# A change to a kernel

A Trainium2 kernel in raw Bass. Each change is traced through the code before it is run; then its result is given, and at the end why.

## The inputs

The reference program's inputs, by name, type and shape:

~~~text
x: float32 [12500, 96]
src: int32 [400000]
dst: int32 [400000]
edge_attr_16: float32 [400000, 16]
L0_gnn_W1: float32 [96, 96]
L0_gnn_att_src1: float32 [96]
L0_gnn_att_dst1: float32 [96]
L0_gnn_b1: float32 [96]
L0_gnn_W2: float32 [96, 96]
L0_gnn_att_src2: float32 [96]
L0_gnn_att_dst2: float32 [96]
L0_gnn_b2: float32 [96]
L0_gnn_gn_weight: float32 [96]
L0_gnn_gn_bias: float32 [96]
L0_gnn_gn_mean_scale: float32 [96]
~~~

## The kernel

This version passes the check below. Parts that the changes do not touch are left out, as marked.

~~~python
from contextlib import ExitStack
import concourse.bass as bass
from concourse import mybir
P = 128
C = 96
BLOCK = 125
BPW = 4
WIN = BLOCK * BPW
ROW = C + 3
SUMS = C + 2
STATE = C + 3
SLOPE_ATT = 0.2
# ... lines 13 to 17 left out
CT = 25
# ... lines 19 to 21 left out
W = 64
CE = CT * P
# ... lines 24 to 36 left out
HI = 50
KN = 2 * HI
CODE = JW * HI
SW = 32
# ... lines 41 to 44 left out
DW = 256
DB = 5
DCAP = DW * DB
DLOW = DCAP - 128
DMAX = DCAP + 64
# ... lines 50 to 54 left out
PAIRS = KN // 2
# ... lines 56 to 60 left out
I32 = mybir.dt.int32
BF16 = mybir.dt.bfloat16
U8 = mybir.dt.uint8
AX = mybir.AxisListType.X
# ... lines 65 to 67 left out
    def start(self, ins):
        ins.then_inc(self.sem, 1)
        self.n += 1
    def settle(self):
        self.eng.wait_ge(self.sem, self.turn + self.n)
    def link(self, ins):
        self.start(ins)
        self.settle()
# ... lines 76 to 82 left out
def gat_kernel(nc, x, src, dst, W1, as1, ad1, b1, W2, as2, ad2, b2, gn_w, gn_b, gn_ms, out):
    N = x.shape[0]
    E = src.shape[0]
    NW = N // WIN
    TILES = E // P
    NCH = TILES // CT
    NG = NCH * GROUPS
    assert N % WIN == 0 and E % P == 0 and x.shape[1] == C
    assert TILES % CT == 0 and NCH <= P
    FIRST_TAIL = HEAD_CHUNKS - 1
    TAIL_CHUNKS = NCH - FIRST_TAIL
# ... lines 94 to 96 left out
    assert NT <= COL_TILES and COL_TILES == COL_GROUPS * BLOCK and NB < NCH
    assert N == BLOCK * KN and BUILT >= HEAD_CHUNKS * CE and TAIL_CHUNKS >= RING + DB * BLOCK_TURNS
    def chunks_of(l):
        return NCH if l == 0 else TAIL_CHUNKS
    def first_of(l):
        return 0 if l == 0 else FIRST_TAIL
    with ExitStack() as ctx:
# ... lines 104 to 112 left out
        dst_pad = dram("dst_pad", [E + 2], I32)
        counts_d = dram("counts_d", [BLOCK, (DMAX + SW) * KN // 4])
        BXW = BPW * C
        acc = sb("acc", [P, N + W])
# ... lines 117 to 126 left out
        minus = sb("minus", [P, 2], I32)
# ... lines 128 to 137 left out
        first_i = sb("first_i", [P, NG], I32)
        first_f = sb("first_f", [P, NG])
        first_all = sb("first_all", [P, NG])
        viol = sb("viol", [P, 4])
        flag = sb("flag", [P, 1], I32)
        head_big = sb("head_big", [P, 1])
        flag_two = sb("flag_two", [P, 1], I32)
        head_viol = sb("head_viol", [1, 8])
        node_a = sb("node_a", [P, 2, KN])
# ... lines 147 to 149 left out
        offs = sb("offs", [1, RING, 16], I32)
        masked = sb("masked", [P, 3])
        t_int = sb("t_int", [P, RING, 4, P], I32)
# ... lines 153 to 159 left out
        arena = sb("arena", [P, 2 * CE])
        row_v, row_next = arena[:, 0:CE], arena[:, CE:2 * CE]
        fr = sb("fr", [P, 4])
        c_idx = sb("c_idx", [P, RING, CT], I32)
# ... lines 164 to 172 left out
        g_src = sb("g_src", [P, 1], I32)
        g_dst = sb("g_dst", [P, 1], I32)
        g_dstrow = sb("g_dstrow", [P, P], I32)
        g_sidx = sb("g_sidx", [P, 1], I32)
# ... lines 177 to 203 left out
        last_i = last_i.bitcast(I32)
        bins, oh_lo, oh_code, junk_b = parts(arena, 2 * SW * KN // 4, 2 * HALF * CODE // 2, 2 * HALF * CODE // 2, SW * KN // 4)
        bulk = parts(arena[:, 2 * SW * KN // 4:], *([COL_GROUPS * P] * 4))
        bulk_i = [bulk[k].bitcast(I32) for k in range(2)]
# ... lines 208 to 212 left out
        iota_wide_i = arena[:, 0:CODE].bitcast(I32)
        t_first, t_last, iota_wide, bases, carries = parts(spare, COL_TILES, COL_TILES, CODE, NB + 1, NB + 1)
        t_first, t_last, bases, carries = t_first.bitcast(I32), t_last.bitcast(I32), bases.bitcast(I32), carries.bitcast(I32)
# ... lines 216 to 223 left out
        counts = arena.bitcast(U8).rearrange("p (d k) -> p k d", k=KN)
# ... lines 225 to 247 left out
        pad_written firsts_in first_row first_spread check_in check_done centred square_used edges_done flag_psum flag_ready
        wt_psum wt_copied square_made var_ready std_ready acc_clear
# ... lines 250 to 252 left out
        prep_in prep_made turned idx_ready dl_ready expanded onehot_turned onehot_copied awin_split own_psum own_ready
        v_col v_turned local_ready ends_turned chains_ready chains_turned m_ready m_turned
        scored factor_ready scaled summed added
        tiles_in zero_filled flag_two_ready
# ... lines 257 to 268 left out
        either = [[sem(f"layer_{l}_{k}") for k in range(21)] for l in range(2)]
# ... lines 270 to 273 left out
        def since(eng, sem_, value):
            if not isinstance(value, int) or value > 0:
                eng.wait_ge(s[sem_] if isinstance(sem_, str) else sem_, value)
# ... lines 277 to 297 left out
        def over_first(eng, turn, chain=None, per_round=0):
# ... lines 299 to 308 left out
            for c in range(rounds * RING, NCH):
# ... lines 310 to 339 left out
                general(l)
        def window_starts(engine, c):
            _, starts = nc.values_load_multi_w_load_instructions(
                first_i[0:1, bass.ds(c * GROUPS, GROUPS)], engines=(engine,), min_val=0, max_val=N - 1,
                skip_runtime_bounds_check_because="the flag sends targets outside of the nodes and wider spans to the general path")
            return starts
        def of_window(ap, w):
            return ap[bass.ds(w * WIN, WIN), :].rearrange("(p b) c -> p b c", b=BPW)
        def cols(w):
            return bass.ds(w * WIN, WIN)
        x_loads = [(w, min(X_LOAD, NW - w)) for w in range(0, NW, X_LOAD)]
        block = ctx.enter_context(nc.Block())
        @block.sync
        def _(sp):
            def passed():
                sp.sem_inc(s["sp_passed"], 1)
            for k, (w, n) in enumerate(x_loads):
                sp.dma_start(big[0:BLOCK, w * BXW:(w + n) * BXW].rearrange("p (w c) -> p w c", c=BXW),
                             x[w * WIN:(w + n) * WIN, :].rearrange("(w p b) c -> p w (b c)", p=BLOCK, b=BPW)).then_inc(x_loaded[k], 16)
            def column(ap):
                return ap.rearrange("(c a) -> c a", a=1)
            for to, of in ((wraw[0:C, 0, :], W1), (wraw[0:C, 1, :], W2),
                           (avec[0:C, 0:1], column(as1)), (avec[0:C, 1:2], column(ad1)),
                           (avec[0:C, 2:3], column(as2)), (avec[0:C, 3:4], column(ad2)),
                           (gn[0:C, 0:1], column(b1)), (gn[0:C, 1:2], column(b2)),
                           (gn[0:C, 2:3], column(gn_w)), (gn[0:C, 3:4], column(gn_b)), (gn[0:C, 4:5], column(gn_ms))):
                sp.dma_start(to, of).then_inc(s["weights_in"], 16)
            by_tile = dst[0:BUILT].rearrange("(t a) -> a t", a=P)
            sp.dma_start(t_first[0:1, 0:NT], by_tile[0:1, :], allow_slow_non_contiguous=True).then_inc(s["tiles_in"], 16)
            sp.dma_start(t_last[0:1, 0:NT], by_tile[P - 1:P, :], allow_slow_non_contiguous=True).then_inc(s["tiles_in"], 16)
            by_group = dst.rearrange("(g a) -> a g", a=GT * P)
# ... lines 371 to 383 stand in the diff
                    sp.wait_ge(s["y_ready"], l * NW + w + 1)
                    passed()
                    sp.dma_start(y_d[l][:, cols(w)], Y[0:C, r, :]).then_inc(ring["y_written"][r], 16)
                    sp.wait_ge(s["tab_copied"], l * NW + w + 1)
                    passed()
                    sp.dma_start(of_window(table, w), tabs[0:BLOCK, r, :, :]).then_inc(ring["table_written"][r], 16)
                over(sp, NW, turn)
            def fast(l):
                count, base = chunks_of(l), first_of(l)
                def load_indices(i, r):
                    if not exists(count, i, r):
                        return
                    c = base + i * RING + r
                    q = l * NCH + i * RING + r
                    since(sp, "prep_made", q)
                    passed()
                    for k, (ap, shift) in enumerate(((src, 0), (dst_pad, 1), (dst_pad, 2), (dst_pad, 0))):
                        sp.dma_start(t_int[0:CT, r, k, :], ap[bass.ds(c * CE + shift, CE)].rearrange("(t p) -> t p", p=P)).then_inc(s["prep_in"], 16)
                def load_windows(i, r):
                    if not exists(count, i, r):
                        return
                    starts = window_starts(mybir.EngineType.SP, base + i * RING + r)
                    since(sp, "awin_split", l * NCH + i * RING + r + 1 - RING)
                    passed()
                    for k, first in enumerate(starts):
                        sp.dma_start(a_win[0:W, r, k, :], table[bass.ds(first, W), C + 1:ROW]).then_inc(ring["awin_in"][r], 16)
                def load_columns():
                    for k, ap in enumerate((src, dst)):
                        sp.dma_start(bulk_i[k][0:BLOCK, :].rearrange("p (g e) -> p g e", g=COL_GROUPS),
                                     ap[0:COL_TILES * P].rearrange("(g p e) -> p g e", p=BLOCK, e=P)).then_inc(s["cols_in"], 16)
                def flush(i, r):
                    if not exists(NB, i, r):
                        return
                    c = i * RING + r
                    sp.wait_ge(s["binned"], BT * (c + 1))
                    passed()
                    since(sp, "flushed", 16 * c)
                    passed()
                    _, (at,) = nc.values_load_multi_w_load_instructions(bases[0:1, bass.ds(c, 1)], engines=(mybir.EngineType.SP,), min_val=0, max_val=DMAX,
                        skip_runtime_bounds_check_because="the flag sends targets outside of the nodes and wider spans to the general path")
                    sp.dma_start(counts_d[:, bass.ds(at * (KN // 4), SW * KN // 4)], bins_w[0:BLOCK, r % 2, :]).then_inc(s["flushed"], 16)
                def load_head(b, u):
                    if u == 0:
                        sp.wait_ge(s["head_free"], b + 1)
                        passed()
                        sp.dma_start(arena[0:BLOCK, :], counts_d[:, bass.ds(b * (DW * KN // 4), DW * KN // 4)]).then_inc(s["counts_in"], 16)
                    first = H_PER_TURN * (u - HEAD_FIRST + 1)
                    for j in range(first, first + H_PER_TURN) if u > HEAD_FIRST - 2 else ():
                        if not 0 <= j < NW:
                            continue
                        if j >= HP:
                            sp.wait_ge(s["applied"], b * PAIRS + BPW // 2 * (j - HP + 1))
                        passed()
                        sp.dma_start(head_h[0:BLOCK, j % HP, :, :],
                                     table[0:N, :].rearrange("(p k) c -> p k c", k=KN)[:, j * BPW:(j + 1) * BPW, :]).then_inc(head_in[j % HP], 16)
                def turn(i, r, head=None):
                    load_indices(*step(i, r, 3))
                    load_windows(*step(i, r, 2))
                    if l == 0:
# ... lines 443 to 455 stand in the diff
                else:
                    sp.dma_start(node_a[0:BLOCK, 0, :], table[0:N, C + 1:C + 2].rearrange("(p k) c -> p (k c)", k=KN),
                                 allow_slow_non_contiguous=True).then_inc(s["node_in"], 16)
                    sp.dma_start(head_a[:, :, :], table[0:DCAP, C + 1:ROW].rearrange("(b p) c -> p b c", p=P),
                                 allow_slow_non_contiguous=True).then_inc(s["node_in"], 16)
                    over_tail(sp, turn)
            def general(l):
                all_landed(sp, "table_written", NW, l + 1)
                def make_state(w):
                    since(sp, g[l]["gi_written"], 16 * w)
                    passed()
                    sp.dma_start(g_init[0:BLOCK, :, :], of_window(table, w)).then_inc(g[l]["gi_in"], 16)
                    sp.wait_ge(g[l]["gi_ready"], w + 1)
                    passed()
                    sp.dma_start(of_window(state, w), g_init[0:BLOCK, :, :]).then_inc(g[l]["gi_written"], 16)
                make_state(0)
                with sp.Fori(1, NW) as w:
                    make_state(w)
                def tile(t):
                    since(sp, g[l]["e_scattered"], 16 * t)
                    passed()
                    sp.dma_start(g_src[:, :], src[bass.ds(t * P, P)].rearrange("(p a) -> p a", a=1)).then_inc(g[l]["e_src"], 16)
                    sp.dma_start(g_dst[:, :], dst[bass.ds(t * P, P)].rearrange("(p a) -> p a", a=1)).then_inc(g[l]["e_dst"], 16)
                    sp.dma_start(g_dstrow[:, :], dst[bass.ds(t * P, P)].rearrange("(a p) -> a p", a=1).to_broadcast([P, P])).then_inc(g[l]["e_dstrow"], 16)
                tile(0)
                with sp.Fori(1, TILES) as t:
                    tile(t)
                sp.wait_ge(g[l]["e_scattered"], 16 * TILES)
                def read_state(w):
                    since(sp, g[l]["gb_turned"], w)
                    passed()
                    sp.dma_start(g_init[0:BLOCK, :, :], of_window(state, w)).then_inc(g[l]["gb_in"], 16)
                read_state(0)
                with sp.Fori(1, NW) as w:
                    read_state(w)
                sp.wait_ge(g[l]["gb_copied"], NW)
            def load_inputs(l):
                all_landed(sp, "y_written", NW, l + 1)
                sp.wait_ge(s["edges_done"], l + 1)
                for row in range(2):
                    sp.dma_start(z_col[0:BLOCK, row, :], acc[C + row:C + row + 1, 0:N]).then_inc(s["z_moved"], 16)
                def load(i, r):
                    if not exists(NW, i, r):
                        return
                    w = i * RING + r
                    since(sp, "h_spread", l * NW + w + 1 - RING)
                    passed()
                    sp.dma_start(Y[0:C, r, :], y_d[l][:, cols(w)]).then_inc(ring["y_in"][r], 16)
                for r in range(RING):
                    load(0, r)
                sp.wait_ge(s["z_split"], l + 1)
                for k in range(PARTS):
# ... lines 508 to 517 stand in the diff
            load_inputs(0)
            store_windows(1)
            sp.wait_ge(s["flag_two_ready"], 1)
            unordered = sp.value_load(flag_two[0:1, 0:1], min_val=0, max_val=1)
            edges(sp, unordered, fast, general, 1)
            load_inputs(1)
            sp.wait_ge(s["gn_ready"], 2)
            def load_last(i, r):
                w = i * RING + r
                since(sp, "v_ready", w + 1 - RING)
                passed()
                sp.dma_start(res[0:C, r, :], y_d[0][:, cols(w)]).then_inc(ring["y_in"][r], 16)
                pi, pr = step(i, r, -RING)
                if exists(NW, pi, pr):
                    sp.wait_ge(ring["table_written"][pr], 16 * rounds_of(NW, 2, pi, pr))
                    passed()
                sp.dma_start(xout[0:BLOCK, r, :, :], of_window(x, w)).then_inc(ring["x_in"][r], 16)
            over(sp, NW, load_last)
        @block.gpsimd
        def _(pool):
            made = Chain(pool, s["own_pool"])
            made.link(pool.memset(ident[:, :], 0.0))
            made.link(pool.memset(ones[:, :], 1.0))
            made.link(pool.memset(zeros[:, :], 0.0))
            made.link(pool.memset(ones_b[:, :], 1.0))
            made.link(pool.affine_select(out=ident[:, :], in_=ident[:, :], compare_op=ALU.not_equal, fill=1.0, base=0,
                                         pattern=[[-1, P]], channel_multiplier=1))
            made.link(pool.affine_select(out=lower[:, :], in_=ones[:, :], compare_op=ALU.is_gt, fill=0.0, base=0,
                                         pattern=[[-1, P]], channel_multiplier=1))
            made.link(pool.memset(wext[:, :, :], 0.0))
            made.link(pool.memset(wext[C:C + 1, :, C:C + 1], 1.0))
            made.link(pool.memset(minus[:, :], -1))
# ... lines 550 to 555 left out
            pool.memset(acc[:, :], 0.0).then_inc(s["acc_clear"], 1)
            last_node = pool.to_reg(N - 1)
            def fast(l):
                def turn(i, r):
                    q = l * NCH + i * RING + r
# ... lines 561 to 595 left out
        def _(act):
            own = Chain(act, s["own_scalar"])
# ... lines 598 to 609 left out
            def fast(l):
                own = Chain(act, own_sems["scalar", "fast", l])
                count = chunks_of(l)
                def indices(i, r):
                    if not exists(count, i, r):
                        return
                    q = l * NCH + i * RING + r
                    act.wait_ge(s["turned"], q + 1)
                    own.link(act.activation(c_dl[:, r, :, :], psT[:, CT:3 * CT].rearrange("p (k t) -> p k t", k=2), ACT.Copy))
                    own.link(act.activation(chain_pen[0:1, r, :, :], psT[0:1, PENS:PENS + 2 * CT].rearrange("p (k t) -> p k t", k=2), ACT.Copy))
# ... lines 620 to 626 left out
                def own_scores(i, r, k):
                    if not exists(count, i, r):
                        return
                    q = l * NCH + i * RING + r
# ... lines 631 to 634 left out
                def clear(c, r):
                    since(act, "flushed", 16 * (c + 1))
                    since(act, "carried", c + 1)
                    act.activation(bins_w[0:BLOCK, r % 2, :], zeros[0:BLOCK, 0:1].to_broadcast([BLOCK, SW * KN // 4]), ACT.Copy).then_inc(s["bins_clear"], 1)
                def carry(i, r):
# ... lines 640 to 647 left out
                    act.activation(bins[0:BLOCK, r % 2, 0:KN], bins[0:BLOCK, 1 - r % 2, bass.ds(at * KN, KN)], ACT.Copy,
# ... lines 649 to 656 left out
                def no_edge(b, j):
                    act.wait_ge(s["counts_in"], 16 * (b + 1))
                    for h in range(2):
                        n = 2 * j + h
                        if n >= 2:
                            act.wait_ge(s["topped"], b * KN + 2 * (n - 1))
# ... lines 663 to 687 left out
                def turn(i, r, head=None):
                    q = l * NCH + i * RING + r
# ... lines 690 to 709 left out
                    own.link(act.activation(c_w[:, PAIR[r], :], c_s[:, 1, :], ACT.Exp))
# ... lines 711 to 717 left out
                if l == 0:
# ... lines 719 to 722 left out
                    over_first(act, turn, own, 3 * RING)
                else:
                    act.wait_ge(s["node_made"], 1)
                    over_tail(act, turn, own, 3 * RING)
                for k in range(GROUPS):
                    scale((count - 1) // RING, (count - 1) % RING, k)
            def general(l):
# ... lines 730 to 732 left out
                with act.Fori(0, NW) as w:
                    act.wait_ge(g[l]["gb_turned"], w + 1)
                    act.activation(acc[0:STATE - 1, cols(w)], psT[0:STATE - 1, 0:WIN], ACT.Copy).then_inc(g[l]["gb_copied"], 1)
            def finish(l):
                def bias(i, r):
# ... lines 738 to 741 left out
                    act.activation(acc[0:C, cols(w)], acc[0:C, cols(w)], ACT.Identity, bias=gn[0:C, l:l + 1],
# ... lines 743 to 750 left out
                def turn(i, r):
# ... lines 752 to 755 left out
                    act.activation(junk[0:C, PAIR[r], :], acc[0:C, cols(w)], ACT.Square, bias=stat[0:C, 8:9],
# ... lines 757 to 763 left out
                own.link(act.activation(stat[0:C, 8:9], win_sum[0:C, 0, 0:1], ACT.Copy, scale=-1.0 / WIN))
# ... lines 765 to 768 left out
            def affine(l, i, r):
                w = i * RING + r
                since(act, "y_ready" if l == 0 else "v_ready", (NW if l == 0 else 0) + w + 1 - RING)
                act.activation(lin[0:C, r, :], acc[0:C, cols(w)], ACT.Identity, bias=stat[0:C, 6:7], scale=stat[0:C, 5:6]).then_inc(s["lin_ready"], 1)
# ... lines 773 to 823 left out
        def _(pe):
# ... lines 825 to 841 left out
            def fast(l):
                count = chunks_of(l)
                def turn_indices(i, r):
                    if not exists(count, i, r):
                        return
                    q = l * NCH + i * RING + r
                    pe.wait_ge(s["prep_made"], q + 1)
# ... lines 849 to 855 left out
                def turn_onehot(i, r, k):
                    if not exists(count, i, r):
                        return
                    q = l * NCH + i * RING + r
# ... lines 860 to 865 left out
                def choose(i, r, k):
                    if not exists(count, i, r):
                        return
                    q = l * NCH + i * RING + r
# ... lines 870 to 882 left out
                def sum_windows(i, r, k):
                    if not exists(count, i, r):
                        return
                    q = l * NCH + i * RING + r
# ... lines 887 to 958 left out
                def turn(i, r, head=None):
                    q = l * NCH + i * RING + r
# ... lines 961 to 1055 left out
            pe.matmul(psE[0:1, 0:1], viol[0:NCH, 0:1], ones[0:NCH, 0:1], start=True, stop=True).then_inc(s["flag_psum"], 1)
# ... lines 1057 to 1059 left out
            finish(0)
            over(pe, NW, lambda i, r: project(1, i, r))
            pe.wait_ge(s["flag_two_ready"], 1)
            unordered = pe.value_load(flag_two[0:1, 0:1], min_val=0, max_val=1)
            edges(pe, unordered, fast, general, 1)
            finish(1)
            def last_turn(i, r):
                w = i * RING + r
                pe.wait_ge(s["v_ready"], w + 1)
                since(pe, "out_ready", w + 1 - 2)
                for b in range(BPW):
                    last = pe.transpose(bank_tab[PAIR[r]][0:BLOCK, b * C:(b + 1) * C], Y[0:C, r, b:WIN:BPW], ident[0:C, 0:C])
                last.then_inc(s["v_back"], 1)
            over(pe, NW, last_turn)
        @block.vector
        def _(dve):
            own = Chain(dve, s["own_vector"])
            link = own.link
            def split_in_parts(link, parts, whole, rest):
                link(dve.tensor_copy(parts[:, 0], whole))
                link(dve.tensor_tensor(rest, whole, parts[:, 0], ALU.subtract))
                link(dve.tensor_copy(parts[:, 1], rest))
                link(dve.tensor_tensor(parts[:, 2], rest, parts[:, 1], ALU.subtract))
            def fast(l):
                own = Chain(dve, own_sems["vector", "fast", l])
                link = own.link
                count, base = chunks_of(l), first_of(l)
                bld = Chain(dve, own_build)
                head_own = Chain(dve, own_head)
                def prepare(i, r):
                    if not exists(count, i, r):
# ... lines 1091 to 1097 stand in the diff
                    own.start(dve.tensor_copy(t_flt[0:CT, b, 0:2, :], t_int[0:CT, b, 0:2, :]))
                    link(dve.tensor_scalar(t_seg[0:CT, b, 0:2, :], t_flt[0:CT, b, 2:4, :], -BIG, None, ALU.mult))
                    to_end, to_start = t_seg[0:CT, b, 0, ::-1], t_seg[0:CT, b, 1, :]
                    own.start(dve.tensor_tensor_scan(t_seg[0:CT, b, 2, ::-1], to_end, to_end, 0.0, ALU.min, ALU.min))
                    link(dve.tensor_tensor_scan(t_seg[0:CT, b, 3, :], to_start, to_start, 0.0, ALU.min, ALU.min))
                    dve.sem_inc(s["prep_made"], 1)
                def localise(i, r):
                    if not exists(count, i, r):
                        return
                    c = base + i * RING + r
                    dve.wait_ge(s["idx_ready"], l * NCH + i * RING + r + 1)
                    by_group = c_dl[:, r, 0, :].rearrange("p (g t) -> p g t", g=GROUPS)
                    if l == 1 and isinstance(c, int) and c == FIRST_TAIL:
                        link(dve.tensor_scalar(c_s[:, 0, :], c_dl[:, r, 0, :], head_end, -OFF_CODE, ALU.is_lt, ALU.mult))
                        link(dve.tensor_tensor(c_dl[:, r, 0, :], c_dl[:, r, 0, :], c_s[:, 0, :], ALU.add))
                    dve.tensor_tensor(by_group, by_group, first_all[:, bass.ds(c * GROUPS, GROUPS)].unsqueeze(2).to_broadcast([P, GROUPS, GT]),
                                      ALU.subtract).then_inc(s["dl_ready"], 1)
                def expand(i, r):
                    if not exists(count, i, r):
                        return
                    q = l * NCH + i * RING + r
                    since(dve, "summed", q + 1 - RING)
                    dve.wait_ge(s["dl_ready"], q + 1)
                    dve.tensor_tensor(onehot[:, r, :, :], iota_bank.unsqueeze(1).to_broadcast([P, CT, W]),
                                      c_dl[:, r, 0, :].unsqueeze(2).to_broadcast([P, CT, W]), ALU.is_equal).then_inc(s["expanded"], 1)
                def split_windows(i, r):
                    if not exists(count, i, r):
                        return
                    dve.wait_ge(ring["awin_in"][r], 16 * GROUPS * rounds_of(NCH, l, i, r))
                    split_in_parts(link, a_parts[0:W, r, :, :, :].rearrange("p g s k -> p s g k"), a_win[0:W, r, :, :], a_rest[0:W, :, :])
                    dve.sem_inc(s["awin_split"], 1)
                def make_columns():
# ... lines 1130 to 1134 left out
                    bld.link(dve.tensor_scalar(d, a, 1.0 / KN, 0.5 / KN - 0.5, ALU.mult, ALU.add))
                    bld.link(dve.tensor_scalar(c, d, ROUND, None, ALU.add))
                    bld.link(dve.tensor_scalar(d, c, ROUND, None, ALU.subtract))
                    bld.link(dve.scalar_tensor_tensor(out=a, in0=d, scalar=-float(KN), in1=a, op0=ALU.mult, op1=ALU.add))
# ... lines 1139 to 1145 left out
                    bld.start(dve.tensor_reduce(masked[0:BLOCK, 2:3], c, AX, ALU.add))
# ... lines 1147 to 1183 left out
                def put(i, r, slot, at):
# ... lines 1185 to 1193 left out
                    place = bins[0:BLOCK, r % 2, bass.ds(at[slot] * KN, JW * KN)].rearrange("p (j n h) -> p j n h", n=2, h=HI)
                    new = bank_build[(BT * r + t) % 2][0:BLOCK, 0:2 * CODE].rearrange("p (n j h) -> p j n h", n=2, h=HI)
                    dve.tensor_tensor(place, new, place, ALU.add).then_inc(s["binned"], 1)
                def find_top(b, j):
                    for k in range(BPW * j, BPW * (j + 1)):
                        n = k // 2
                        dve.wait_ge(s["none_made"], b * KN + 2 * (n + 1))
                        if n > 0:
                            dve.wait_ge(s["topped"], b * KN + 2 * n)
# ... lines 1203 to 1208 left out
                def merge_top(b):
                    dve.wait_ge(s["topped"], b * KN + KN)
                    head_own.link(dve.tensor_copy(top[0:BLOCK, :], bank_top[:, 1, :]))
                    dve.tensor_tensor(top[0:BLOCK, :], bank_top[:, 0, :], top[0:BLOCK, :], ALU.min).then_inc(s["top_ready"], 1)
                def head_rows(b):
                    a_s, a_d = head_a[:, bass.ds(b * 2, 2), 0], head_a[:, bass.ds(b * 2, 2), 1]
                    dve.wait_ge(s["top_turned"], b + 1)
                    head_own.link(dve.tensor_reduce(mneg[:, :], head_turn, AX, ALU.min))
# ... lines 1217 to 1244 left out
                def head_work(head, at):
# ... lines 1246 to 1256 left out
                    if u == BLOCK_TURNS - 1 and at == 5:
                        dve.wait_ge(s["applied"], b * PAIRS + PAIRS)
                        place = acc[0:SUMS, bass.ds(b * DW, DW)]
                        head_own.link(dve.tensor_tensor(place, place, head_out[0:SUMS, :], ALU.add))
                        dve.sem_inc(s["head_free"], 1)
                def add_windows(i, r, starts):
                    if not exists(count, i, r):
                        return
                    q = l * NCH + i * RING + r
                    dve.wait_ge(s["summed"], q + 1)
                    for k, first in enumerate(starts):
                        if k == 0:
                            link(dve.tensor_tensor(acc[0:C + 1, bass.ds(first, 1)], acc[0:C + 1, bass.ds(first, 1)], bank_sum[PAIR[r]][0:C + 1, FACTOR:FACTOR + 1], ALU.mult))
                        link(dve.tensor_tensor(acc[0:SUMS, bass.ds(first, W)], acc[0:SUMS, bass.ds(first, W)],
                                               bank_sum[PAIR[r]][0:SUMS, k * W:(k + 1) * W], ALU.add))
                    dve.sem_inc(s["added"], 1)
                def turn(i, r, head=None):
                    q = l * NCH + i * RING + r
# ... lines 1275 to 1277 left out
                    dve.wait_ge(ring["gathered"][r], 16 * CT * rounds_of(NCH, l, i, r))
                    dve.wait_ge(s["own_psum"], (q + 1) * TURNS)
                    chosen = psT[:, 3 * CT:(3 + 2 * PARTS) * CT].rearrange("p (t s k) -> p t k s", s=PARTS, k=2)
                    link(dve.tensor_reduce(c_own[:, r, :, :], chosen, AX, ALU.add))
# ... lines 1282 to 1287 left out
                    own.start(dve.tensor_copy(fr[0:1, 0:1], chain[0:1, 1, CT:CT + 1]))
# ... lines 1289 to 1291 left out
                    own.start(dve.tensor_tensor_scan(chain[0:1, 0, CT - 1::-1], chain_pen[0:1, r, 0, ::-1], psH[0:1, HEAD + CT - 1:HEAD - 1:-1],
# ... lines 1293 to 1314 left out
                    own.start(dve.tensor_scalar(fr[0:1, 2:3], fr[0:1, 0:1], fr[0:1, 1:2], 0.0, ALU.subtract, ALU.min))
# ... lines 1316 to 1322 left out
                    own.start(dve.tensor_tensor(c_s[:, 0, :], c_q[:, 1, :], c_q[:, 2, :], ALU.subtract))
                    dve.tensor_tensor(c_s[:, 1, :], c_q[:, 0, :], c_q[:, 1, :], ALU.subtract)
                    own.settle()
# ... lines 1326 to 1333 left out
                            put(i, r, slot, at)
                    head_work(head, 4)
                    add_windows(*before, starts)
                    if l == 0:
                        for slot in range(5, BT):
                            put(i, r, slot, at)
                    head_work(head, 5)
                link(dve.memset(chain[0:1, 1, CT:CT + 1], -BIG))
                for r in range(2):
                    prepare(0, r)
                for r in range(2):
                    localise(0, r)
                all_landed(dve, "table_written", NW, l + 1)
                all_landed(dve, "y_written", NW, l + 1)
                link(dve.tensor_copy(iota_bank, iota[:, :]))
                if l == 0:
                    link(dve.tensor_copy(iota_code, iota_wide))
                    make_places()
                else:
                    dve.wait_ge(s["node_in"], 32)
                    link(dve.tensor_scalar(node_a[0:BLOCK, 1, :], node_a[0:BLOCK, 0, :], SLOPE_ATT, None, ALU.mult))
                    link(dve.memset(rmat[:, :, :], 0.0))
                    dve.sem_inc(s["node_made"], 1)
                    dve.sem_inc(s["head_free"], 1)
                for r in range(2):
                    expand(0, r)
                    split_windows(0, r)
                if l == 0:
                    link(dve.memset(seen[0:BLOCK, :, :], 0.0))
                    link(dve.memset(offs[0:1, 0, :], 0))
                    link(dve.tensor_copy(offs[0:1, 0, AT_PLACES + LATE:AT_PLACES + BT], t_first[0:1, 0:BT - LATE]))
# ... lines 1365 to 1370 stand in the diff
                add_windows(*last, window_starts(mybir.EngineType.DVE, base + count - 1))
                if l == 0:
                    dve.wait_ge(s["seen_ready"], NB)
                    link(dve.tensor_reduce(masked[0:BLOCK, 0:1], seen[0:BLOCK, 0, :], AX, ALU.add))
                    link(dve.tensor_reduce(masked[0:BLOCK, 1:2], seen[0:BLOCK, 1, :], AX, ALU.add))
                    link(dve.tensor_tensor(masked[0:BLOCK, 0:1], masked[0:BLOCK, 0:1], masked[0:BLOCK, 1:2], ALU.subtract))
                    link(dve.scalar_tensor_tensor(out=masked[0:BLOCK, 0:1], in0=masked[0:BLOCK, 2:3], scalar=1.0 / OFF_TILE, in1=masked[0:BLOCK, 0:1], op0=ALU.mult, op1=ALU.add))
                    dve.sem_inc(s["seen_summed"], 1)
                    dve.wait_ge(s["flag_psum"], 2)
                    link(dve.tensor_scalar(flag_two[0:1, :], psH[0:1, SEEN:SEEN + 1], float(COL_TILES * P), None, ALU.not_equal))
                dve.sem_inc(s["edges_done"], 1)
            def general(l):
                own = Chain(dve, own_sems["vector", "general", l])
                link = own.link
                def make_state(w):
                    dve.wait_ge(g[l]["gi_in"], 16 * w + 16)
                    link(dve.tensor_tensor(g_alph[0:BLOCK, :], g_init[0:BLOCK, :, C + 1], g_init[0:BLOCK, :, C + 2], ALU.add))
                    dve.scalar_tensor_tensor(out=g_init[0:BLOCK, :, C + 1], in0=g_alph[0:BLOCK, :], scalar=SLOPE_ATT, in1=g_alph[0:BLOCK, :],
                                             op0=ALU.mult, op1=ALU.max).then_inc(g[l]["gi_ready"], 1)
                make_state(0)
                with dve.Fori(1, NW) as w:
                    own.enter(w - 1, 1)
                    make_state(w)
                own.leave(NW - 1)
                def tile(t):
                    dve.wait_ge(g[l]["e_dst"], 16 * t + 16)
                    dve.wait_ge(g[l]["e_dstrow"], 16 * t + 16)
                    since(dve, g[l]["e_scattered"], 16 * t)
                    link(dve.tensor_copy(g_c[:, 0:1], g_dst[:, :]))
                    link(dve.tensor_copy(g_tmp[:, :], g_dstrow[:, :]))
                    link(dve.tensor_scalar(g_eq[:, :], g_tmp[:, :], g_c[:, 0:1], None, ALU.is_equal))
                    link(dve.tensor_tensor(g_tmp[:, :], g_eq[:, :], lower[:, :], ALU.mult))
                    link(dve.tensor_reduce(g_c[:, 1:2], g_tmp[:, :], AX, ALU.add))
# ... lines 1404 to 1412 left out
                    link(dve.tensor_reduce(g_c[:, 6:7], g_tmp[:, :], AX, ALU.max))
# ... lines 1414 to 1423 left out
                with dve.Fori(1, TILES) as t:
                    own.enter(t - 1, 12)
                    tile(t)
                own.leave(TILES - 1)
# ... lines 1428 to 1432 left out
            def finish(l):
                def add(i, r):
# ... lines 1435 to 1438 left out
                    dve.tensor_tensor(acc[0:C, cols(w)], acc[0:C, cols(w)], lin[0:C, r, :], ALU.add).then_inc(s["norm_ready"], 1)
                def turn(i, r):
# ... lines 1441 to 1445 left out
                    dve.tensor_tensor(acc[0:C, cols(w)], acc[0:C, cols(w)], bank_z[PAIR[r]][0:C, 0:WIN], ALU.mult).then_inc(s["both_made"], 1)
# ... lines 1447 to 1456 left out
                link(dve.tensor_reduce(stat[0:C, 0:1], win_sum[0:C, 0, :], AX, ALU.add))
                link(dve.tensor_reduce(stat[0:C, 2:3], win_sum[0:C, 1, :], AX, ALU.add))
# ... lines 1459 to 1471 left out
            def variance(k):
# ... lines 1473 to 1476 left out
                link(dve.tensor_reduce(xs[0:BLOCK, 0, blocks], squares[0:BLOCK, at:at + n * BXW].rearrange("p (b c) -> p b c", c=C), AX, ALU.add))
                dve.sem_inc(s["square_used"], 1)
            for k, (w, n) in enumerate(x_loads):
# ... lines 1480 to 1482 left out
                link(dve.tensor_reduce(xs[0:BLOCK, 3, blocks], xw, AX, ALU.add))
# ... lines 1484 to 1488 left out
            dve.tensor_scalar(xs[0:BLOCK, 1, :], xs[0:BLOCK, 0, :], 1.0 / C, EPS, ALU.mult, ALU.add).then_inc(s["var_ready"], 1)
            dve.wait_ge(s["std_ready"], 1)
            link(dve.reciprocal(xs[0:BLOCK, 3, :], xs[0:BLOCK, 2, :]))
            def first_turn(i, r):
                w = i * RING + r
                since(dve, "xt_done", w + 1 - RING)
                dve.scalar_tensor_tensor(out=xn[0:BLOCK, r, :, :], in0=big[0:BLOCK, bass.ds(w * BXW, BXW)].rearrange("p (b c) -> p b c", c=C), scalar=0.0,
                                         in1=xs[0:BLOCK, 3, bass.ds(w * BPW, BPW)].unsqueeze(2).to_broadcast([BLOCK, BPW, C]), op0=ALU.max, op1=ALU.mult).then_inc(s["xn_ready"], 1)
            over(dve, NW, first_turn)
            dve.wait_ge(s["tiles_in"], 32)
            ends = t_last[0:1, BT - 1:NT - 1:BT]
            own.start(dve.tensor_scalar(head_viol[0:1, 0:1], t_last[0:1, NT - 1:NT], float(DMAX), None, ALU.is_gt))
            own.start(dve.tensor_scalar(head_viol[0:1, 1:2], t_last[0:1, NT - BT - 1:NT - BT], float(DLOW - SW), None, ALU.is_lt))
            own.start(dve.tensor_scalar(head_viol[0:1, 2:3], t_first[0:1, BT - 1:BT], float(SW - JW), None, ALU.is_gt))
            own.start(dve.tensor_tensor(viol_row[0:1, 0:NT], t_last[0:1, 0:NT], t_first[0:1, 0:NT], ALU.subtract))
            link(dve.tensor_tensor(viol_row[0:1, NT:NT + NB - 1], t_first[0:1, 2 * BT - 1:NT:BT], ends, ALU.subtract))
            own.start(dve.tensor_scalar(viol_row[0:1, 0:NT], viol_row[0:1, 0:NT], float(JW), None, ALU.is_ge))
            link(dve.tensor_scalar(viol_row[0:1, NT:NT + NB - 1], viol_row[0:1, NT:NT + NB - 1], float(SW - JW), None, ALU.is_gt))
            own.start(dve.tensor_reduce(head_viol[0:1, 3:4], viol_row[0:1, 0:NT + NB - 1], AX, ALU.add))
            dve.wait_ge(s["firsts_in"], 32)
            dve.tensor_copy(last_f[0:1, :], last_i[0:1, :])
            link(dve.tensor_copy(first_f[0:1, :], first_i[0:1, :]))
            own.start(dve.tensor_scalar(head_viol[0:1, 6:7], first_f[0:1, 0:1], 0.0, None, ALU.is_lt))
            link(dve.tensor_scalar(head_viol[0:1, 7:8], last_f[0:1, NG - 1:NG], float(N - 1), None, ALU.is_gt))
            dve.sem_inc(s["first_row"], 1)
            at_end, at_tail = first_f[0:1, HEAD_CHUNKS * GROUPS:HEAD_CHUNKS * GROUPS + 1], first_f[0:1, FIRST_TAIL * GROUPS:FIRST_TAIL * GROUPS + 1]
            own.start(dve.tensor_scalar(head_viol[0:1, 4:5], at_end, float(DCAP), None, ALU.is_gt))
            link(dve.tensor_tensor(head_viol[0:1, 5:6], at_tail, at_end, ALU.is_ge))
            link(dve.tensor_tensor(last_f[0:1, :], last_f[0:1, :], first_f[0:1, :], ALU.subtract))
            link(dve.tensor_scalar(last_f[0:1, :], last_f[0:1, :], float(W), None, ALU.is_ge))
# ... lines 1519 to 1527 stand in the diff
            own.start(dve.tensor_scalar(flag[0:1, :], viol[0:1, 2:3], 0.5, None, ALU.is_ge))
            link(dve.tensor_scalar(flag_two[0:1, :], viol[0:1, 2:3], 0.5, None, ALU.is_ge))
            dve.sem_inc(s["flag_ready"], 1)
            dve.wait_ge(s["first_spread"], 1)
            for at in range(0, NG, 512):
                width = min(512, NG - at)
# ... lines 1534 to 1540 stand in the diff
            finish(0)
            def second_turn(i, r):
                w = i * RING + r
                dve.wait_ge(s["lin_ready"], w + 1)
                d = RING
                if exists(NW, *step(i, r, -d)):
                    dve.wait_ge(s["projected"], NW + w + 1 - d)
                    pi, pr = step(i, r, -d)
                    dve.wait_ge(ring["y_written"][pr], 16 * rounds_of(NW, 1, pi, pr))
                dve.scalar_tensor_tensor(out=Y[0:C, r, :], in0=lin[0:C, r, :], scalar=SLOPE_ACT, in1=lin[0:C, r, :],
                                         op0=ALU.mult, op1=ALU.max).then_inc(s["y_ready"], 1)
                dve.tensor_scalar(acc[0:SUMS, cols(w)], ident[0:SUMS, 0:1].to_broadcast([SUMS, WIN]), 0.0, None, ALU.mult)
            over(dve, NW, second_turn)
            unordered = dve.value_load(flag_two[0:1, 0:1], min_val=0, max_val=1)
            edges(dve, unordered, fast, general, 1)
            finish(1)
            def last_turn(i, r):
                w = i * RING + r
                dve.wait_ge(s["lin_ready"], w + NW + 1)
                dve.wait_ge(ring["y_in"][r], 16 * rounds_of(NW, 2, i, r))
                link(dve.tensor_tensor(res[0:C, r, :], lin[0:C, r, :], res[0:C, r, :], ALU.add))
                since(dve, "v_back", w + 1 - RING)
                dve.scalar_tensor_tensor(out=Y[0:C, r, :], in0=res[0:C, r, :], scalar=SLOPE_ACT, in1=res[0:C, r, :],
                                         op0=ALU.mult, op1=ALU.max).then_inc(s["v_ready"], 1)
                add_x(*step(i, r, -1))
            def add_x(i, r):
                if not exists(NW, i, r):
                    return
                dve.wait_ge(s["v_back"], i * RING + r + 1)
                dve.wait_ge(ring["x_in"][r], 16 * rounds_of(NW, 0, i, r))
                dve.tensor_tensor(xout[0:BLOCK, r, :, :], bank_tab[PAIR[r]][0:BLOCK, 0:BXW].rearrange("p (b c) -> p b c", b=BPW),
                                  xout[0:BLOCK, r, :, :], ALU.add).then_inc(s["out_ready"], 1)
            over(dve, NW, last_turn, own, RING)
            add_x((NW - 1) // RING, (NW - 1) % RING)
_INS = ["x", "src", "dst", "L0_gnn_W1", "L0_gnn_att_src1", "L0_gnn_att_dst1", "L0_gnn_b1", "L0_gnn_W2", "L0_gnn_att_src2",
# ... lines 1576 to 1591 left out
~~~

## The check

Each version is built for the chip and then run in the instruction-level simulator with its race detector on. The run must end, and the outputs must be finite and agree with the reference within bounds. A version can fail by a data race, a semaphore race, a deadlock, NaN or inf, wrong values, a read of memory that it has not written, or a refusal by the build. The simulator fills memory that was never written with NaN and refuses most reads of bytes that still belong to an earlier tile. The race detector takes semaphore waits and drains, with what follows from them, as order. Queue order serves between TensorE's matmuls and transposes, except in the row-tile case below; on another engine it does not order a compute instruction's write after an earlier compute instruction's read, whatever the distance. It also counts as data races, when nothing orders them, two engines on one PSUM bank and 32-partition quadrant, reads included; two matmuls from different row tiles of one tiling mode into one bank and quadrant; and two Pool instructions in which different Q7 cores both read or both write the same 16 partitions, the cores being counted from each operand's start partition. A wait on an engine's compute instruction covers its earlier compute instructions. Most reads of SBUF or PSUM bytes last written under another tensor's name are refused, padding included.

## Change 1, to the kernel above

~~~diff
--- before.py
+++ after.py
@@ -371,13 +371,11 @@
             sp.dma_start(first_i[0:1, :], by_group[0:1, :], allow_slow_non_contiguous=True).then_inc(s["firsts_in"], 16)
             sp.dma_start(last_i[0:1, :], by_group[GT * P - 1:GT * P, :], allow_slow_non_contiguous=True).then_inc(s["firsts_in"], 16)
             sp.wait_ge(s["consts_made"], 1)
-            sp.dma_start(dst_pad[1:E + 1].rearrange("(p a) -> p a", p=P), dst.rearrange("(p a) -> p a", p=P)).then_inc(s["pad_written"], 16)
-            sp.dma_start(dst_pad[0:1].rearrange("(p a) -> p a", p=1), minus[0:1, 0:1]).then_inc(s["pad_written"], 16)
-            sp.dma_start(dst_pad[E + 1:E + 2].rearrange("(p a) -> p a", p=1), minus[0:1, 1:2]).then_inc(s["pad_written"], 16)
+            sp.dma_start(row_v[0:NCH, :].bitcast(I32), dst.rearrange("(c e) -> c e", e=CE)).then_inc(s["check_in"], 16)
+            sp.dma_start(row_next[0:NCH - 1, 0:1].bitcast(I32), dst[CE:E].rearrange("(c e) -> c e", e=CE)[:, 0:1],
+                         allow_slow_non_contiguous=True).then_inc(s["check_in"], 16)
+            sp.dma_start(row_next[NCH - 1:NCH, 0:1].bitcast(I32), dst[E - 1:E].rearrange("(p a) -> p a", p=1)).then_inc(s["check_in"], 16)
             sp.dma_start(table[N:N + W, :], zeros[0:W, 0:ROW]).then_inc(s["pad_written"], 16)
-            sp.wait_ge(s["pad_written"], 64)
-            sp.dma_start(row_v[0:NCH, :].bitcast(I32), dst_pad[0:E].rearrange("(c e) -> c e", e=CE)).then_inc(s["check_in"], 16)
-            sp.dma_start(row_next[0:NCH, :].bitcast(I32), dst_pad[1:E + 1].rearrange("(c e) -> c e", e=CE)).then_inc(s["check_in"], 16)
             def store_windows(l):
                 def turn(i, r):
                     w = i * RING + r
@@ -443,13 +441,36 @@
                         flush(*step(i, r, -1))
                     elif head:
                         load_head(*head)
+                def load_first(c):
+                    sp.dma_start(t_int[0:CT, c, 0, :], src[c * CE:(c + 1) * CE].rearrange("(t p) -> t p", p=P)).then_inc(s["prep_in"], 16)
+                    for k in (1, 2):
+                        sp.dma_start(t_int[0:CT, c, k, :], dst[c * CE + k - 1:(c + 1) * CE + k - 1].rearrange("(t p) -> t p", p=P)).then_inc(s["prep_in"], 16)
+                    if c > 0:
+                        sp.dma_start(t_int[0:CT, c, 3, :], dst[c * CE - 1:(c + 1) * CE - 1].rearrange("(t p) -> t p", p=P)).then_inc(s["prep_in"], 16)
+                    else:
+                        sp.dma_start(t_int[1:CT, 0, 3, :], dst[P - 1:CE - 1].rearrange("(t p) -> t p", p=P)).then_inc(s["prep_in"], 16)
+                        sp.dma_start(t_int[0:1, 0, 3, 1:P], dst[0:P - 1].rearrange("(t p) -> t p", t=1)).then_inc(s["prep_in"], 16)
+                        sp.dma_start(t_int[0:1, 0, 3, 0:1], minus[0:1, 0:1]).then_inc(s["prep_in"], 16)
                 for c in range(3):
-                    load_indices(0, c)
+                    if l == 0:
+                        load_first(c)
+                    else:
+                        load_indices(0, c)
                 if l == 0:
                     load_columns()
                 all_landed(sp, "table_written", NW, l + 1)
+                if l == 0:
+                    sp.wait_ge(s["pad_written"], 16)
                 for c in range(2):
                     load_windows(0, c)
+                if l == 0:
+                    sp.dma_start(dst_pad[1:E + 1].rearrange("(p a) -> p a", p=P), dst.rearrange("(p a) -> p a", p=P)).then_inc(s["pad_written"], 16)
+                    sp.dma_start(dst_pad[0:1].rearrange("(p a) -> p a", p=1), minus[0:1, 0:1]).then_inc(s["pad_written"], 16)
+                    sp.dma_start(dst_pad[E + 1:E + 2].rearrange("(p a) -> p a", p=1), minus[0:1, 1:2]).then_inc(s["pad_written"], 16)
+                    sp.wait_ge(s["acc_clear"], 1)
+                    sp.dma_start(counts_d[:, DLOW * KN // 4:DCAP * KN // 4], acc[0:BLOCK, 0:(DCAP - DLOW) * KN // 4]).then_inc(s["zero_filled"], 16)
+                    sp.wait_ge(s["pad_written"], 64)
+                    sp.wait_ge(s["zero_filled"], 16)
                 if l == 0:
                     over_first(sp, turn)
                     sp.wait_ge(s["flushed"], 16 * NB)
@@ -508,10 +529,7 @@
                     for z in range(2):
                         sp.dma_start(z_rows[k:k + 1, z, :], z_parts[0:BLOCK, k, z, :]).then_inc(s["z_back"], 16)
                 over(sp, NW, lambda i, r: load(*step(i, r, RING)))
-            sp.wait_ge(s["acc_clear"], 1)
-            sp.dma_start(counts_d[:, DLOW * KN // 4:DCAP * KN // 4], acc[0:BLOCK, 0:(DCAP - DLOW) * KN // 4]).then_inc(s["zero_filled"], 16)
             store_windows(0)
-            sp.wait_ge(s["zero_filled"], 16)
             sp.wait_ge(s["flag_ready"], 1)
             unordered = sp.value_load(flag[0:1, 0:1], min_val=0, max_val=1)
             edges(sp, unordered, fast, general, 0)
@@ -1091,7 +1109,7 @@
                         return
                     q = l * NCH + i * RING + r
                     b = r
-                    dve.wait_ge(s["prep_in"], 64 * (q + 1))
+                    dve.wait_ge(s["prep_in"], 64 * (q + 1) + 32)
                     since(dve, "turned", q + 1 - RING)
                     at = t_int[0:CT, b, 1:2, :].to_broadcast([CT, 2, P])
                     link(dve.tensor_tensor(t_flt[0:CT, b, 2:4, :], at, t_int[0:CT, b, 2:4, :], ALU.not_equal))
@@ -1365,6 +1383,7 @@
                     make_columns()
                 last = (count - 1) // RING, (count - 1) % RING
                 if l == 0:
+                    dve.wait_ge(s["zero_filled"], 16)
                     over_first(dve, turn, own, 32 * RING)
                 else:
                     over_tail(dve, turn, own, 31 * RING, head_own, 14)
@@ -1519,9 +1538,10 @@
             link(dve.tensor_reduce(viol[0:1, 1:2], last_f[0:1, :], AX, ALU.add))
             link(dve.tensor_reduce(viol[0:1, 3:4], head_viol[0:1, 0:8], AX, ALU.add))
             link(dve.tensor_tensor(viol[0:1, 1:2], viol[0:1, 1:2], viol[0:1, 3:4], ALU.add))
-            dve.wait_ge(s["check_in"], 32)
-            link(dve.tensor_tensor(row_v[0:NCH, :], row_v[0:NCH, :].bitcast(I32), row_next[0:NCH, :].bitcast(I32), ALU.is_gt))
-            link(dve.tensor_reduce(viol[0:NCH, 0:1], row_v[0:NCH, :], AX, ALU.add))
+            dve.wait_ge(s["check_in"], 48)
+            own.start(dve.tensor_tensor(row_next[0:NCH, 1:CE], row_v[0:NCH, 0:CE - 1].bitcast(I32), row_v[0:NCH, 1:CE].bitcast(I32), ALU.is_gt))
+            link(dve.tensor_tensor(row_next[0:NCH, 0:1], row_v[0:NCH, CE - 1:CE].bitcast(I32), row_next[0:NCH, 0:1].bitcast(I32), ALU.is_gt))
+            link(dve.tensor_reduce(viol[0:NCH, 0:1], row_next[0:NCH, :], AX, ALU.add))
             dve.sem_inc(s["check_done"], 1)
             dve.wait_ge(s["flag_psum"], 1)
             link(dve.tensor_tensor(viol[0:1, 2:3], psE[0:1, 0:1], viol[0:1, 1:2], ALU.add))
@@ -1534,7 +1554,6 @@
                 link(dve.tensor_copy(first_all[:, at:at + width], [psD, psZ][at // 512][:, 0:width]))
             link(dve.memset(head_big[:, :], BIG))
             dve.wait_ge(s["acc_clear"], 1)
-            dve.wait_ge(s["zero_filled"], 16)
             unordered = dve.value_load(flag[0:1, 0:1], min_val=0, max_val=1)
             edges(dve, unordered, fast, general, 0)
             dve.sem_inc(s["flag_two_ready"], 1)
~~~

### Trace

1. The hunks in order.
 - SP head: the `dst_pad` writes and the wait `pad_written` 64 leave. `row_v` loads from `dst`, and `row_next` gets only column 0, from two DMAs. `check_in` now totals 48.
 - SP fast: `load_first(c)` fills `t_int[0:CT, c, 0..3, :]` for chunks 0 to 2 of layer 0 and increments `prep_in`. A wait `pad_written` 16 is added. The `dst_pad` writes, the `counts_d` zero fill and the waits 64 and 16 move here.
 - SP before `store_windows(0)`: the zero fill and its wait leave.
 - DVE `prepare`: the `prep_in` wait grows by 32.
 - DVE fast: a `zero_filled` wait stands before `over_first`.
 - DVE check: the comparison writes `row_next` in two pieces, and the `check_in` wait is 48.
 - DVE before `edges`: the `zero_filled` wait leaves.

2. The check loads. The first fills rows 0 to NCH-1 of `row_v`. The second fills column 0 of rows 0 to NCH-2 from `dst[CE]`, `dst[2*CE]` and so on. The third fills row NCH-1 with `dst[E-1]`. That is three DMAs at 16 each, 48 in all. `dve.wait_ge(s["check_in"], 48)` needs every one of them, so no subset can meet it. This closes.

3. The check arithmetic. The first op writes `row_next[:, 1:CE]`, which has CE-1 columns, from `row_v[:, 0:CE-1]` and `row_v[:, 1:CE]`. The second overwrites column 0, comparing `row_v[:, CE-1]` with the next chunk's first value. In the last row that compares `dst[E-1]` with itself and gives 0. Are all columns written before the reduce? Columns 1 to CE-1 come from the `start` op and column 0 from the `link`, whose `settle` waits for both counts. The two ops write disjoint columns and only read `row_v`. The column-0 op reads and writes the same element, as an in-place op does. All operands are in SBUF and start at partition 0. This closes.

4. `pad_written`. The table tail DMA brings 16 and is the only increment issued before `sp.wait_ge(s["pad_written"], 16)`. The other three are issued afterwards, and the wait is then 64, the full total. Neither SP wait can be met by a mixture. Any waiter in left-out lines is not visible.

5. `dst_pad` readers. `load_indices` reads it in layer 0 only from `over_first` on, because chunks 0 to 2 use `load_first`. `sp.wait_ge(s["pad_written"], 64)` precedes `over_first(sp, turn)`. Layer 1 follows on the same engine. This closes.

6. `load_first` contents. Slice 1 is `dst[c*CE:]`, which equals `dst_pad` shifted by 1. Slice 2 is one element later, which equals shift 2. Slice 3 is one earlier, which equals shift 0. For c = 0 slice 3 comes in three pieces: rows 1 to 24 from `dst[127:3199]`, 3072 elements or 24 by 128; row 0 columns 1 to 127 from `dst[0:127]`; and column 0 from `minus`, which is -1. `minus` is made by Pool, and SP has passed `consts_made`. Values and shapes agree.

7. `prep_in` totals. Chunk 0 has 1 + 2 + 3 = 6 DMAs, which add 96. Chunks 1 and 2 have 4 DMAs each, which add 64. The waits are 96 for q = 0, 160 for q = 1 and 224 for q = 2, equal to the running totals. Later chunks add 64 each, so the offset of 32 holds through layer 1. The arithmetic is right.

8. Can the wait of 96 be met by increments other than chunk 0's? Before the change each chunk went through `load_indices`, which holds `since(sp, "prep_made", q)` before its DMAs. Chunk 1 was issued only after `prep_made` reached 1, that is after `prepare` had waited for chunk 0 and used it. Chunk 2 waited for 2. Only one chunk's 64 was therefore ever in flight on `prep_in`.
 `load_first` contains no wait at all. The loop `for c in range(3)` issues 6 + 4 + 4 = 14 DMAs back to back, 224 increments in flight on one semaphore. The Trainium skill's DMA page says completion is not FIFO per issuing engine, that each DMA's increments come from engines that finish independently, and that two DMAs in flight sharing one semaphore let a wait pass before the earlier one has landed.

9. A concrete schedule. The `t_int[0:1, 0, 3, 0:1]` DMA of chunk 0 and one more of its six are still moving, so chunk 0 has given 64. Two DMAs of chunk 1 finish and give 32. `prep_in` reads 96 and `dve.wait_ge(s["prep_in"], 64 * (q + 1) + 32)` passes for q = 0. `prepare` then reads `t_int[0:CT, 0, 2:4, :]` while the DMA still writes it. The same holds for q = 1 at 160 with chunk 2's increments. Does an earlier wait on DVE order this? DVE reaches `prepare(0, 0)` after `flag_ready` and the `first_all` copies. No printed wait there concerns these DMAs, which SP issues after its own `flag_ready` wait. Only the wait for q = 2 at 224 would demand all three chunks, and it does not stand before q = 0. The suspicion stays open to a failure.

10. The moved zero fill. It reads `acc` after `acc_clear`. DVE writes `acc` in `add_windows` only inside `over_first`, after its new `zero_filled` wait. The flushes into `counts_d` follow SP's own wait for 16. Could the new wait deadlock? SP needs `table_written` and `acc_clear` on the way, plus the loaded windows, whose `since(awin_split, q + 1 - RING)` is not positive for the first two. DVE waits for `table_written`, expands and splits the first windows, then waits for `zero_filled`. Nothing SP needs there comes from DVE past that wait. This closes.

11. Weighing. The check, the padding move and the zero fill hold up. The fault met first is in `load_first`: without the `prep_made` gate, three chunks' DMAs share `prep_in`, and the first `prepare` wait can be met by different increments. The unordered read of `t_int` is its consequence, possible on some schedules. The ambiguous wait exists on every schedule, since nothing orders the increments. The forecast is a semaphore race on `prep_in`, with a data race on `t_int` as the second possibility.

Verdict before the run: it fails with a semaphore race (chance of passing: 6 in 100).

### Result

The version failed with a semaphore race.

~~~text
SemaphoreRace: DVE (I-18142) waits for semaphore $149 prep_in >= 96, which can be met by SP (I-216) (incremented it to 16), SP (I-217) (incremented it to 32), SP (I-218) (incremented it to 48), SP (I-219) (incremented it to 64), SP (I-220) (incremented it to 80), SP (I-221) (incremented it to 96) and also by SP (I-221) (incremented it to 96), SP (I-222) (incremented it to 112), SP (I-223) (incremented it to 128), SP (I-224) (incremented it to 144), SP (I-225) (incremented it to 160), SP (I-226) (incremented it to 176): on hardware the wait may pass after either.
~~~

## Trying a fix

Step 8 already found this: the wait is `prepare` at q = 0, where I-216 to I-221 are chunk 0's six DMAs and 96, and I-222 to I-226 with I-221 are the mixture reaching 176 without the others. `load_first` needs the `prep_made` gate that `load_indices` holds, including for chunk 2 at wait 160.

~~~diff
--- before.py
+++ after.py
@@ -443,4 +443,6 @@
                         load_head(*head)
                 def load_first(c):
+                    since(sp, "prep_made", c)
+                    passed()
                     sp.dma_start(t_int[0:CT, c, 0, :], src[c * CE:(c + 1) * CE].rearrange("(t p) -> t p", p=P)).then_inc(s["prep_in"], 16)
                     for k in (1, 2):
~~~

Chunk 1's increments now follow `prep_made` 1, which DVE gives after its wait for 96 has passed, and chunk 2's follow `prep_made` 2, so 96, 160 and 224 are each met in one way. DVE makes both increments before its `zero_filled` wait, so no cycle of waits forms. The added `passed()` calls restore the count the passing kernel had. What remains is a hidden fault in the moved zero fill, the padding or a left-out line. Chance of passing: 84 in 100.

The patched version passed the check.

The run confirms that 96, 160 and 224 can each be met in one way only; the patched version was not run on a chip. The first try's "reaching 176 without the others" is false: the six listed increments give 96, and 176 is the running total of all eleven. The `since` gate cures the fault and keeps the rest of the change, but gives up overlapping the first three chunks' loads. In the printed lines nothing waits on `sp_passed`.

## Why change 1 failed

The rule comes from the DMA page of the Trainium skill: DMAs finish independently, and two in flight on one semaphore can fill each other's count. In the passing kernel `since(sp, "prep_made", q)` protected these lines, because `prepare` raises `prep_made` only after its own wait on `prep_in`. Without it `prepare` could read `t_int` before chunk 0 has landed, so a chip could read stale indices too (not run).

The trace in hindsight. The verdict before the run was right. Step 8 decided it, and step 9 gave a schedule.

Recounting 96, 160, 224 and the 48 of `check_in` against the code agrees. One phrase of step 10 is inexact: `add_windows` does not run only inside `over_first`, because `add_windows(*last, ...)` stands after it. That call still follows the `zero_filled` wait, so the step's conclusion holds.

The first result settles that the 96 wait is ambiguous. The data race on `t_int` named second is not in the message, and the patched version closes it with the same gate. Step 4 left unseen `pad_written` waiters open; the patched version keeps the changed padding lines and passes, which closes that for the checker. The moved zero fill of step 10 also stands in the patched version.

To carry over. When a new loader replaces one that waited before each batch, check whether several batches now share a completion semaphore in flight, because a running-total wait can then be met by a later batch's DMAs.
